# First version of a fused two-block graph-attention kernel: bit-masked fp8 aggregation, software-pipelined by hand across all five engines

A Trainium2 kernel in raw Bass, reviewed for correctness before it was run.

## The reference

~~~python
import numpy as np
import jax
import jax.numpy as jnp
def _softmax(x, axis=-1):
    return jax.nn.softmax(x, axis=axis)
def _gelu(x):
    return jax.nn.gelu(x, approximate=True)
def _silu(x):
    return jax.nn.silu(x)
def _sigmoid(x):
    return jax.nn.sigmoid(x)
def _layernorm(x, axis=-1, eps=1e-05):
    m = jnp.mean(x, axis=axis, keepdims=True)
    v = jnp.var(x, axis=axis, keepdims=True)
    return (x - m) / jnp.sqrt(v + eps)
def _scatter_add(tgt, idx, src, axis=0):
    return tgt.at[idx].add(src)
def _segment_sum(src, seg, n):
    return jax.ops.segment_sum(src, seg, n)
kernel_name = 'mk_adj_preln_d2_adj_r2_16b2fa'
def setup_inputs(seed: int=0):
    np.random.seed(seed)
    _w = jnp.asarray
    def _rec_inputs():
        import jax
        import jax.numpy as jnp
        _gk = jax.random.key(seed)
        x = 0.0002141 + 1 * jax.random.normal(jax.random.fold_in(_gk, 1), (4096, 64), jnp.float32)
        _a = jax.random.bernoulli(jax.random.fold_in(_gk, 2), 0.00195312, (4096, 4096))
        adj = _a.astype(jnp.int32)
        return (x, adj)
    x, adj = _rec_inputs()
    def _L0_gnn_setup():
        import jax, jax.numpy as jnp
        import numpy as np
        N = 6144
        IN_C = 64
        OUT_C = 64
        NEG_INF = -1000000000.0
        key = jax.random.key(seed)
        k1, k2, k3, k4 = jax.random.split(key, 4)
        x = jax.random.normal(k1, (N, IN_C), dtype=jnp.float32)
        edge_index = jax.random.randint(k2, (N, N), 0, 2, dtype=jnp.int32)
        weight_w = jax.random.normal(k3, (IN_C, OUT_C), dtype=jnp.float32) * (1.0 / np.sqrt(IN_C))
        weight_a = jax.random.normal(k4, (2 * OUT_C, 1), dtype=jnp.float32) * (1.0 / np.sqrt(OUT_C))
        bias = jnp.zeros((OUT_C,), dtype=jnp.float32)
        return {'x': x, 'edge_index': edge_index, 'weight_w': weight_w, 'weight_a': weight_a, 'bias': bias}
    _L0_gnn_all = _L0_gnn_setup()
    _L0_gnn_in = {k: v for k, v in _L0_gnn_all.items() if k in ('weight_w', 'weight_a', 'bias')}
    del _L0_gnn_all
    def _L1_gnn_setup():
        import jax, jax.numpy as jnp
        import numpy as np
        N = 2048
        C = 64
        GDEP = 2
        HID = 32
        ALPHA = 0.2
        NEG_INF = jnp.float32(-9000000000000000.0)
        def _gat_layer(h, adj_mask, W_l, lw, lb, a):
            Wh = h @ W_l
            L1, L2 = (lw[:C], lw[C:])
            u = Wh @ L1 @ a
            v = Wh @ L2 @ a
            c = lb @ a
            e = jax.nn.leaky_relu(u + v.T + c, negative_slope=ALPHA)
            scores = jnp.where(adj_mask, e, NEG_INF)
            att = jax.nn.softmax(scores, axis=1)
            return jax.nn.elu(att @ Wh)
        key = jax.random.key(seed)
        ks = jax.random.split(key, 8)
        x = jax.random.normal(ks[0], (N, C), jnp.float32)
        adj = jax.random.randint(ks[1], (N, N), 0, 2, jnp.int32)
        W = jax.random.normal(ks[2], (GDEP, C, C), jnp.float32) / np.sqrt(C)
        lin_w = jax.random.normal(ks[3], (GDEP, 2 * C, HID), jnp.float32) / np.sqrt(2 * C)
        lin_b = jnp.zeros((GDEP, HID), jnp.float32)
        attn = jax.random.normal(ks[4], (GDEP, HID, 1), jnp.float32) / np.sqrt(HID)
        mlp_w = jax.random.normal(ks[5], ((GDEP + 1) * C, C), jnp.float32) / np.sqrt((GDEP + 1) * C)
        mlp_b = jnp.zeros((C,), jnp.float32)
        return dict(x=x, adj=adj, W=W, lin_w=lin_w, lin_b=lin_b, attn=attn, mlp_w=mlp_w, mlp_b=mlp_b)
    _L1_gnn_all = _L1_gnn_setup()
    _L1_gnn_in = {k: v for k, v in _L1_gnn_all.items() if k in ('W', 'lin_w', 'lin_b', 'attn', 'mlp_w', 'mlp_b')}
    del _L1_gnn_all
    return {'x': x, 'adj': adj, 'L0_gnn_weight_w': _L0_gnn_in['weight_w'], 'L0_gnn_weight_a': _L0_gnn_in['weight_a'], 'L0_gnn_bias': _L0_gnn_in['bias'], 'L1_gnn_W': _L1_gnn_in['W'], 'L1_gnn_lin_w': _L1_gnn_in['lin_w'], 'L1_gnn_lin_b': _L1_gnn_in['lin_b'], 'L1_gnn_attn': _L1_gnn_in['attn'], 'L1_gnn_mlp_w': _L1_gnn_in['mlp_w'], 'L1_gnn_mlp_b': _L1_gnn_in['mlp_b']}
def reference(x, adj, L0_gnn_weight_w, L0_gnn_weight_a, L0_gnn_bias, L1_gnn_W, L1_gnn_lin_w, L1_gnn_lin_b, L1_gnn_attn, L1_gnn_mlp_w, L1_gnn_mlp_b):
    import jax
    import jax.numpy as jnp
    def _L0_gnn_ref(x, edge_index, weight_w, weight_a, bias):
        import jax, jax.numpy as jnp
        import numpy as np
        N = 6144
        IN_C = 64
        OUT_C = 64
        NEG_INF = -1000000000.0
        wh = x @ weight_w
        a_src = weight_a[:OUT_C, 0]
        a_dst = weight_a[OUT_C:, 0]
        e = (wh @ a_src)[:, None] + (wh @ a_dst)[None, :]
        e = jax.nn.leaky_relu(e, negative_slope=0.01)
        scores = jnp.where(edge_index > 0, e, NEG_INF)
        attention = jax.nn.softmax(scores, axis=1)
        out = attention @ wh
        return out + bias
    def _L1_gnn_ref(x, adj, W, lin_w, lin_b, attn, mlp_w, mlp_b):
        import jax, jax.numpy as jnp
        import numpy as np
        N = 2048
        C = 64
        GDEP = 2
        HID = 32
        ALPHA = 0.2
        NEG_INF = jnp.float32(-9000000000000000.0)
        def _gat_layer(h, adj_mask, W_l, lw, lb, a):
            Wh = h @ W_l
            L1, L2 = (lw[:C], lw[C:])
            u = Wh @ L1 @ a
            v = Wh @ L2 @ a
            c = lb @ a
            e = jax.nn.leaky_relu(u + v.T + c, negative_slope=ALPHA)
            scores = jnp.where(adj_mask, e, NEG_INF)
            att = jax.nn.softmax(scores, axis=1)
            return jax.nn.elu(att @ Wh)
        mask = adj > 0
        h = x
        outs = [h]
        for i in range(GDEP):
            h = ALPHA * x + (1.0 - ALPHA) * _gat_layer(h, mask, W[i], lin_w[i], lin_b[i], attn[i])
            outs.append(h)
        ho = jnp.concatenate(outs, axis=-1)
        return ho @ mlp_w + mlp_b
    h = jnp.maximum(_layernorm(x, axis=-1), 0.0)
    x = x + _L0_gnn_ref(h, adj, L0_gnn_weight_w, L0_gnn_weight_a, L0_gnn_bias)
    h = jnp.maximum(_layernorm(x, axis=-1), 0.0)
    x = x + _L1_gnn_ref(h, adj, L1_gnn_W, L1_gnn_lin_w, L1_gnn_lin_b, L1_gnn_attn, L1_gnn_mlp_w, L1_gnn_mlp_b)
    return x
_drawn_inputs = setup_inputs
def setup_inputs(seed=0):
    import zlib
    import numpy as np
    out = dict(_drawn_inputs(seed))
    spreads = {'L0_gnn_bias': (0.0, 0.1), 'L1_gnn_lin_b': (0.0, 0.8), 'L1_gnn_mlp_b': (0.0, 0.1)}
    factors = {'L1_gnn_lin_w': 2.978, 'L1_gnn_attn': 2.914}
    for name, (base, spread) in spreads.items():
        noise = np.random.default_rng([zlib.crc32(name.encode()), seed]).standard_normal(out[name].shape)
        drawn = base * np.exp(spread * noise) if base else spread * noise
        out[name] = jnp.asarray(drawn.astype(out[name].dtype))
    for name, factor in factors.items():
        out[name] = (out[name] * factor).astype(out[name].dtype)
    return out
~~~

## The kernel

A first version; none has passed the check yet.

The kernel computes both pre-norm graph-attention blocks (three attention layers) in one launch. It factors exp(leaky_relu(u+v+c)) into per-row and per-column exponentials, so each layer becomes two masked matmuls with fp8 0/1-style masks and a three-way bf16 split of the weighted features. Adjacency is read once and kept as two bits per byte pair of blocks. Each block's epilogue, transpose and projection are interleaved into the groups of the next block, at positions set by constants per layer, so that all engines stay busy.

~~~python
from contextlib import ExitStack
import concourse.bass as bass
from concourse import mybir
F32 = mybir.dt.float32
BF16 = mybir.dt.bfloat16
FP8 = mybir.dt.float8e4
U8 = mybir.dt.uint8
I8 = mybir.dt.int8
U32 = mybir.dt.uint32
I32 = mybir.dt.int32
ALU = mybir.AluOpType
ACT = mybir.ActivationFunctionType
AX = mybir.AxisListType
P = 128
N = 4096
C = 64
E1 = C + 1
HID = 32
T = N // P
BT = 4
BW = BT * P
NB = T // BT
GT = 4
NG = T // GT
GW = GT * BW // 4
PARTS = 3
TSLOTS = 4
STAGES = 4
LAYERS = 3
ALPHA = (0.01, 0.2, 0.2)
SLOTS = (4, 8, 8)
SHIFT = 60.0
EPS = 1e-5
MIX = 0.2
BIT = (0x20, 0x10)
ACT_TILES = ((3, 3), (3, 2), (3, 2))
DVE_AT = (3, 6, 6)
PE_TURN_AT = (5, 5, 5)
PE_PROJ_AT = (6, 6, 6)
ACT_EXP_AT, ACT_TURN_AT, ACT_PROJ_AT = 5, 6, 7
def build(nc, x, adj, bias0, mlp_b, w, wT, a0, lT, attn, lin_b, mlp_w, out):
    x_v = x.rearrange("(p t) c -> p t c", t=T)
    out_v = out.rearrange("(p t) c -> p t c", t=T)
    with ExitStack() as ctx:
        def sb(name, shape, dt):
            return ctx.enter_context(nc.sbuf_tensor(name, shape, dt))
        def sem(name):
            return ctx.enter_context(nc.semaphore(name))
        mask = sb("mask", [P, NB // 2, NG * GW], U32)
        room = sb("room", [P, 8 * 2 * GW + STAGES * 4 * GW - 4 * 2 * GW], U32)
        signs = sb("signs", [P, TSLOTS, GW], U32)
        oddbits = sb("oddbits", [P, GW], U32)
        U = sb("U", [P, N], F32)
        Y = sb("Y", [P, T, 2 * PARTS * E1], BF16)
        Wh = sb("Wh", [P, T, E1], F32)
        X = sb("X", [P, T, C], F32)
        H = sb("H", [P, T, C], F32)
        yf = sb("yf", [P, 2, GT, 2, E1], F32)
        S = sb("S", [P, BT, 2, E1], F32)
        num = sb("num", [P, BT, E1], F32)
        num2 = sb("num2", [P, BT, E1], F32)
        hn = sb("hn", [P, 2, BT, C], F32)
        hT = sb("hT", [C, BW], F32)
        vu = sb("vu", [P, T, 2], F32)
        v = sb("v", [P, T], F32)
        nv = sb("nv", [P, T], F32)
        bd = sb("bd", [P, 2, T], F32)
        ac = sb("ac", [P, 2, T], F32)
        z = sb("z", [P, T], F32)
        az = sb("az", [P, T], F32)
        zm = sb("zm", [P, T], F32)
        vmax = sb("vmax", [P, 1], F32)
        vtop = sb("vtop", [1, 1], F32)
        V = sb("V", [P, 1], F32)
        whsum = sb("whsum", [P, E1], F32)
        mean = sb("mean", [P, E1], F32)
        small = sb("small", [P, 4, T], F32)
        half = sb("half", [P, T], F32)
        ident = sb("ident", [P, P], F32)
        ones = sb("ones", [P, P], F32)
        bias_sb = sb("bias_sb", [P, C], F32)
        mlpb_sb = sb("mlpb_sb", [P, C], F32)
        rhs = sb("rhs", [C, LAYERS, C + 2], F32)
        wub = sb("wub", [C, LAYERS, P], F32)
        avu = sb("avu", [C, LAYERS, 2], F32)
        attn_sb = sb("attn_sb", [HID, 2], F32)
        linb_sb = sb("linb_sb", [HID, 2], F32)
        mlp_sb = sb("mlp_sb", [C, LAYERS, C], F32)
        cc = sb("cc", [P, LAYERS], F32)
        ps = ctx.enter_context(nc.psum_tensor("ps", [P, 2, BT, 512], F32))
        params_in = sem("params_in")
        x_in = sem("x_in")
        adj_in = [sem(f"adj_in{s}") for s in range(STAGES)]
        stored = sem("stored")
        const_ready = sem("const_ready")
        cleared = sem("cleared")
        prep_psum = sem("prep_psum")
        prep_copied = sem("prep_copied")
        dve_step = sem("dve_step")
        var_ready = sem("var_ready")
        rstd_ready = sem("rstd_ready")
        centred = sem("centred")
        squared = sem("squared")
        stage_read = sem("stage_read")
        edges_ready = sem("edges_ready")
        act_signs = sem("act_signs")
        dve_signs = sem("dve_signs")
        neg_ready = sem("neg_ready")
        pos_ready = sem("pos_ready")
        bits_used = sem("bits_used")
        elu_in = sem("elu_in")
        elu_exp = sem("elu_exp")
        h_ready = sem("h_ready")
        turned = sem("turned")
        hT_ready = sem("hT_ready")
        projected = sem("projected")
        wh_ready = sem("wh_ready")
        x_added = sem("x_added")
        x_biased = sem("x_biased")
        part_max = sem("part_max")
        part_max_row = sem("part_max_row")
        top_ready = sem("top_ready")
        top_spread = sem("top_spread")
        exps_in = sem("exps_in")
        bd_ready = sem("bd_ready")
        ac_ready = sem("ac_ready")
        y_product = sem("y_product")
        y_high = sem("y_high")
        y_rest = sem("y_rest")
        y_mid = sem("y_mid")
        y_ready = sem("y_ready")
        whsum_ready = sem("whsum_ready")
        mean_psum = sem("mean_psum")
        mean_ready = sem("mean_ready")
        def slot(s, which):
            return room[:, (2 * s + which) * GW:(2 * s + which + 1) * GW]
        def weights(s, which, j, i):
            at = (j * BT + i) * P
            return slot(s, which).bitcast(FP8)[:, at:at + P]
        def stage(q):
            at = 4 * 2 * GW + q * 4 * GW
            return room[:, at:at + 4 * GW].bitcast(I32)
        def edges(pair, g):
            return mask[:, bass.ds(pair, 1), g * GW:(g + 1) * GW].rearrange("p o w -> p (o w)")
        def urow(pair, u):
            return U[:, bass.ds((2 * pair + u) * BW, BW)]
        def tiles(t, pair, u):
            return t[:, bass.ds((2 * pair + u) * BT, BT)]
        def parts(g0, g1, part):
            return Y[:, g0:g1, :].rearrange("p t (g k c) -> p t g k c", g=2, k=PARTS)[:, :, :, part, :]
        prep = signs[:, :, :].rearrange("p s w -> p (s w)").bitcast(F32)
        wT_sb = prep[0:C, 0:LAYERS * C].rearrange("p (l c) -> p l c", l=LAYERS)
        lT_sb = prep[0:HID, 256:512].rearrange("p (l k c) -> p l k c", l=2, k=2)
        linb_w = prep[0:HID, 512:768].rearrange("p (l c) -> p l c", l=2)
        share = yf[:, :, :, :, :].rearrange("p s t k c -> p (s t k c)")[:, 0:2 * BT * C].rearrange(
            "p (s t c) -> p s t c", s=2, t=BT)
        def squares(t):
            return Y[:, t, 0:2 * C].bitcast(F32)
        def yhat(j, which):
            return Y[:, j, which * PARTS * E1:(which + 1) * PARTS * E1]
        def wide(ap, n):
            return ap.rearrange("p (t o) -> p t o", o=1).broadcast_to([P, ap.shape[1], n])
        def bank(u, b):
            return ps[:, u, b, :]
        def blocks(eng, body):
            body(0, 0)
            body(0, 1)
            with eng.Fori(1, NB // 2) as pair:
                body(pair, 0)
                body(pair, 1)
        def before(pair, u):
            return (pair, 0) if u else (pair - 1, 1)
        def epi(layer, pair, u):
            return (2 * pair + u) + NB * (layer + 1)
        def unit(layer, pair, u, g):
            return (2 * pair + u) * NG + g + layer * NB * NG
        block = ctx.enter_context(nc.Block())
        @block.sync
        def _(sp):
            sp.dma_start(X[:, 0:T // 2, :], x_v[:, 0:T // 2, :]).then_inc(x_in, 16)
            sp.dma_start(X[:, T // 2:T, :], x_v[:, T // 2:T, :]).then_inc(x_in, 16)
            sp.dma_start(rhs[:, :, 0:C], w).then_inc(params_in, 16)
            sp.dma_start(wT_sb[:, :, :], wT).then_inc(params_in, 16)
            sp.dma_start(avu[:, 0, :], a0).then_inc(params_in, 16)
            sp.dma_start(lT_sb[:, :, :, :], lT).then_inc(params_in, 16)
            sp.dma_start(attn_sb[:, :], attn).then_inc(params_in, 16)
            sp.dma_start(linb_sb[:, :], lin_b).then_inc(params_in, 16)
            sp.dma_start(mlp_sb[:, :, :], mlp_w).then_inc(params_in, 16)
            sp.dma_start(bias_sb[:, :], bias0).then_inc(params_in, 16)
            sp.dma_start(mlpb_sb[:, :], mlp_b).then_inc(params_in, 16)
            def load(pair, u):
                for g in range(NG):
                    G = (2 * pair + u) * NG + g
                    if not (isinstance(pair, int) and G < STAGES):
                        sp.wait_ge(stage_read, G - STAGES + 1)
                    sp.dma_start(stage(g % STAGES), adj[bass.ds(G, 1), :, :].rearrange("o p w -> (o p) w")
                                 ).then_inc(adj_in[g % STAGES], 16)
            blocks(sp, load)
            def store(pair, u):
                sp.wait_ge(x_added, epi(1, pair, u) + 1)
                sp.dma_start(out_v[:, bass.ds((2 * pair + u) * BT, BT), :], tiles(X, pair, u)).then_inc(stored, 16)
            blocks(sp, store)
            sp.wait_ge(stored, 16 * NB)
        @block.tensor
        def _(pe):
            pe.wait_ge(params_in, 16 * 9)
            pe.wait_ge(cleared, 4)
            for l in range(2):
                pe.matmul(bank(0, 0)[0:C, 2 * l:2 * l + 1], lT_sb[:, l, 1, :], attn_sb[:, l:l + 1], start=True, stop=True)
                pe.matmul(bank(0, 0)[0:C, 2 * l + 1:2 * l + 2], lT_sb[:, l, 0, :], attn_sb[:, l:l + 1], start=True, stop=True)
                last = pe.matmul(bank(0, 1)[:, l:l + 1], linb_w[:, l, :], attn_sb[:, l:l + 1], start=True, stop=True)
            last.then_inc(prep_psum, 1)
            pe.wait_ge(prep_copied, 1)
            for l in range(LAYERS):
                last = pe.matmul(bank(0, 2)[0:C, 2 * l:2 * l + 2], wT_sb[:, l, :], avu[:, l, :], start=True, stop=True)
            last.then_inc(prep_psum, 1)
            pe.wait_ge(prep_copied, 2)
            pe.wait_ge(const_ready, 1)
            def turn(layer, pair, u):
                e = epi(layer, pair, u)
                pe.wait_ge(h_ready, e + 1)
                if layer < 0 and pair >= 1:
                    pe.wait_ge(wh_ready, e - 1)
                for i in range(BT):
                    h = H[:, (2 * pair + u) * BT + i, :] if layer < 0 else hn[:, u, i, :]
                    last = pe.transpose(bank(u, 0)[0:C, i * P:(i + 1) * P], h, ident[:, :])
                last.then_inc(turned, 1)
            def project(layer, pair, u):
                e = epi(layer, pair, u)
                pe.wait_ge(hT_ready, e + 1)
                for i in range(BT):
                    h = hT[:, i * P:(i + 1) * P]
                    if layer < 2:
                        last = pe.matmul(bank(u, 1)[:, i * (C + 2):(i + 1) * (C + 2)], h, rhs[:, layer + 1, :], start=True, stop=True)
                    if layer >= 0:
                        last = pe.matmul(bank(u, 2)[:, i * C:(i + 1) * C], h, mlp_sb[:, layer, :], start=True, stop=True)
                if layer < 2:
                    last = pe.matmul(bank(u, 3), wub[:, layer + 1, :], hT[:, :], start=True, stop=True)
                last.then_inc(projected, 1)
            for b in range(NB):
                turn(-1, b // 2, b % 2)
                if b:
                    project(-1, (b - 1) // 2, (b - 1) % 2)
            project(-1, NB // 2 - 1, 1)
            for layer in range(LAYERS):
                pe.wait_ge(part_max, layer + 1)
                pe.transpose(bank(1, 0)[0:1, 0:P], vmax[:, :], ident[:, :]).then_inc(part_max_row, 1)
                pe.wait_ge(top_ready, layer + 1)
                pe.matmul(bank(1, 1)[:, 0:1], ones[0:1, :], vtop[:, :], start=True, stop=True).then_inc(top_spread, 1)
                def sums(pair, u, layer=layer):
                    first = isinstance(pair, int)
                    if first and u:
                        pe.wait_ge(mean_ready, layer + 1)
                    if not first:
                        pe.wait_ge(wh_ready, epi(layer, pair, u) - 1)
                    for g in range(NG):
                        G = unit(layer, pair, u, g)
                        if g == PE_TURN_AT[layer] and not (first and not u):
                            turn(layer, *before(pair, u))
                        if g == PE_PROJ_AT[layer] and not (first and not u):
                            project(layer, *before(pair, u))
                        if first and not u:
                            if g == 4:
                                pe.wait_ge(whsum_ready, layer + 1)
                                pe.matmul(bank(1, 2)[:, 0:E1], ones[:, :], whsum[:, :], start=True, stop=True).then_inc(mean_psum, 1)
                            pe.wait_ge(y_ready, layer * NG + g + 1)
                        pe.wait_ge(pos_ready, G + 1)
                        s = g % SLOTS[layer]
                        for jj in range(GT):
                            j = g * GT + jj
                            for i in range(BT):
                                for which in (1, 0):
                                    k = 1 - which
                                    last = pe.matmul(
                                        bank(u, i)[:, k * PARTS * E1:(k + 1) * PARTS * E1],
                                        weights(s, which, jj, i), yhat(j, k),
                                        start=(j == 0 and k == 0), stop=(j == T - 1), skip_group_check=True)
                        last.then_inc(bits_used, 1)
                blocks(pe, sums)
                turn(layer, NB // 2 - 1, 1)
                project(layer, NB // 2 - 1, 1)
        @block.gpsimd
        def _(pool):
            pool.memset(ident[:, :], 0.0).then_inc(cleared, 1)
            pool.memset(ones[:, :], 1.0).then_inc(cleared, 1)
            pool.memset(half[:, :], -0.5).then_inc(cleared, 1)
            pool.wait_ge(cleared, 3)
            pool.affine_select(out=ident[:, :], in_=ident[:, :], compare_op=ALU.not_equal, fill=1.0,
                               base=0, pattern=[[-1, P]], channel_multiplier=1).then_inc(const_ready, 1)
            def rstd(n, a, b):
                pool.wait_ge(var_ready, n + 1)
                pool.tensor_tensor(small[:, 2, a:b], small[:, 1, a:b], half[:, a:b], ALU.pow).then_inc(rstd_ready, 1)
            def all_tiles(t):
                return t[:, :].rearrange("p (o c) -> p o c", o=1).broadcast_to([P, T, C])
            rstd(0, 0, T // 2)
            rstd(1, T // 2, T)
            pool.wait_ge(params_in, 16 * 9)
            pool.tensor_tensor(X[:, :, :], X[:, :, :], all_tiles(bias_sb), ALU.add).then_inc(x_biased, 1)
            for layer in range(LAYERS):
                for g in range(NG):
                    n = layer * NG + g
                    if g == 0:
                        pool.wait_ge(bd_ready, layer + 1)
                        pool.wait_ge(wh_ready, NB * (layer + 1))
                    if n >= 2:
                        pool.wait_ge(y_ready, n - 1)
                    t = slice(g * GT, (g + 1) * GT)
                    for k in range(2):
                        last = pool.tensor_tensor(yf[:, g % 2, :, k, :], Wh[:, t, :], wide(bd[:, k, t], E1), ALU.mult)
                    last.then_inc(y_product, 1)
                def add(pair, u, layer=layer):
                    if layer == 0:
                        rstd(2 + (2 * pair + u), 0, BT)
                    pool.wait_ge(wh_ready, epi(layer, pair, u) + 1)
                    pool.tensor_tensor(tiles(X, pair, u), tiles(X, pair, u), share[:, u, :, :], ALU.add).then_inc(x_added, 1)
                if layer == 1:
                    pool.wait_ge(x_added, NB)
                    pool.tensor_tensor(X[:, :, :], X[:, :, :], all_tiles(mlpb_sb), ALU.add).then_inc(x_biased, 1)
                    pool.wait_ge(x_biased, 2)
                blocks(pool, add)
        @block.scalar
        def _(act):
            def turn_out(layer, pair, u):
                e = epi(layer, pair, u)
                act.wait_ge(turned, e + 1)
                if not (layer < 0 and isinstance(pair, int) and pair == 0 and u == 0):
                    act.wait_ge(projected, e)
                act.copy(hT[:, :], bank(u, 0)[0:C, :]).then_inc(hT_ready, 1)
            def project_out(layer, pair, u):
                act.wait_ge(projected, epi(layer, pair, u) + 1)
                if layer < 2:
                    both = bank(u, 1)[:, 0:BT * (C + 2)].rearrange("p (t c) -> p t c", t=BT)
                    act.copy(tiles(vu, pair, u), both[:, :, C:C + 2])
                    act.copy(tiles(Wh, pair, u)[:, :, 0:C], both[:, :, 0:C])
                    last = act.activation(urow(pair, u), bank(u, 3), ACT.Identity, bias=cc[:, layer + 1:layer + 2])
                if layer >= 0:
                    if not (layer == 0 and isinstance(pair, int) and pair == 0):
                        act.wait_ge(x_added, epi(layer - 1, pair, u) - 1)
                    last = act.copy(share[:, u, :, :], bank(u, 2)[:, 0:BT * C].rearrange("p (t c) -> p t c", t=BT))
                last.then_inc(wh_ready, 1)
            act.wait_ge(centred, 1)
            for n in range(2):
                act.wait_ge(centred, n + 1)
                t = slice(n * T // 2, (n + 1) * T // 2)
                act.activation(squares(t), H[:, t, :], ACT.Square).then_inc(squared, 1)
            act.wait_ge(prep_copied, 2)
            for b in range(NB):
                turn_out(-1, b // 2, b % 2)
                if b:
                    project_out(-1, (b - 1) // 2, (b - 1) % 2)
            project_out(-1, NB // 2 - 1, 1)
            for layer in range(LAYERS):
                act.wait_ge(exps_in, 2 * layer + 1)
                act.activation(bd[:, :, :], bd[:, :, :], ACT.Exp).then_inc(bd_ready, 1)
                act.wait_ge(exps_in, 2 * layer + 2)
                act.activation(ac[:, :, :], ac[:, :, :], ACT.Exp).then_inc(ac_ready, 1)
                def signs_of(pair, u, layer=layer):
                    first = isinstance(pair, int)
                    for g in range(NG):
                        G = unit(layer, pair, u, g)
                        n = layer * NG + g
                        if first and not u:
                            act.wait_ge(y_product, n + 1)
                            act.copy(parts(g * GT, (g + 1) * GT, 0), yf[:, g % 2, :, :, :]).then_inc(y_high, 1)
                        if not (first and not u and g < TSLOTS and layer == 0):
                            act.wait_ge(neg_ready, G - TSLOTS + 1)
                        s8 = signs[:, g % TSLOTS, :].bitcast(I8)
                        for jj in range(ACT_TILES[layer][g % 2]):
                            j = g * GT + jj
                            last = act.activation(s8[:, jj * BW:(jj + 1) * BW], urow(pair, u), ACT.Sign, bias=v[:, j:j + 1])
                        last.then_inc(act_signs, 1)
                        if first and not u:
                            act.wait_ge(y_rest, n + 1)
                            act.copy(parts(g * GT, (g + 1) * GT, 1), yf[:, g % 2, :, :, :]).then_inc(y_mid, 1)
                            continue
                        if layer and g == ACT_EXP_AT:
                            elu(*before(pair, u))
                        if g == ACT_TURN_AT:
                            turn_out(layer, *before(pair, u))
                        if g == ACT_PROJ_AT:
                            project_out(layer, *before(pair, u))
                def elu(pair, u, layer=layer):
                    act.wait_ge(elu_in, (2 * pair + u) + (layer - 1) * NB + 1)
                    act.activation(S[:, :, 0, 0:C], num2[:, :, 0:C], ACT.Exp).then_inc(elu_exp, 1)
                blocks(act, signs_of)
                if layer:
                    elu(NB // 2 - 1, 1)
                turn_out(layer, NB // 2 - 1, 1)
                project_out(layer, NB // 2 - 1, 1)
        @block.vector
        def _(dve):
            chain = [0]
            def link(ins):
                chain[0] += 1
                ins.then_inc(dve_step, 1)
                dve.wait_ge(dve_step, chain[0])
            def steps(base, per, pair, u):
                at = [0]
                def step(ins):
                    at[0] += 1
                    assert at[0] <= per
                    ins.then_inc(dve_step, 1)
                    dve.wait_ge(dve_step, (2 * pair + u) * per + (base + at[0]))
                return step, at
            link(dve.memset(Wh[:, :, C:E1], 1.0))
            link(dve.memset(cc[:, 0:1], 0.0))
            halves = [slice(0, T // 2), slice(T // 2, T)]
            for n, t in enumerate(halves):
                dve.wait_ge(x_in, 16 * (n + 1))
                link(dve.tensor_reduce(small[:, 0, t], X[:, t, :], AX.X, ALU.add))
                link(dve.tensor_scalar(small[:, 0, t], small[:, 0, t], 1.0 / C, None, ALU.mult))
                dve.tensor_tensor(H[:, t, :], X[:, t, :], wide(small[:, 0, t], C), ALU.subtract).then_inc(centred, 1)
            for n, t in enumerate(halves):
                dve.wait_ge(squared, n + 1)
                link(dve.tensor_reduce(small[:, 1, t], squares(t), AX.X, ALU.add))
                dve.tensor_scalar(small[:, 1, t], small[:, 1, t], 1.0 / C, EPS, ALU.mult, ALU.add).then_inc(var_ready, 1)
            for n, t in enumerate(halves):
                dve.wait_ge(rstd_ready, n + 1)
                link(dve.tensor_tensor(H[:, t, :], H[:, t, :], wide(small[:, 2, t], C), ALU.mult))
                dve.tensor_scalar(H[:, t, :], H[:, t, :], 0.0, None, ALU.max).then_inc(h_ready, NB // 2)
            dve.wait_ge(params_in, 16 * 9)
            dve.wait_ge(cleared, 3)
            for l in range(2):
                last = dve.tensor_scalar(linb_w[:, l, :], ones[0:HID, :], linb_sb[:, l:l + 1], None, ALU.mult)
            last.then_inc(cleared, 1)
            dve.wait_ge(prep_psum, 1)
            dve.tensor_copy(avu[:, 1:3, :], bank(0, 0)[0:C, 0:4].rearrange("p (l k) -> p l k", l=2))
            dve.tensor_copy(cc[:, 1:3], bank(0, 1)[:, 0:2]).then_inc(prep_copied, 1)
            dve.wait_ge(prep_psum, 2)
            link(dve.tensor_copy(rhs[:, :, C:C + 2], bank(0, 2)[0:C, 0:6].rearrange("p (l k) -> p l k", l=LAYERS)))
            for l in range(LAYERS):
                last = dve.tensor_scalar(wub[:, l, :], ones[0:C, :], rhs[:, l, C + 1:C + 2], None, ALU.mult)
            last.then_inc(prep_copied, 1)
            for layer in range(LAYERS):
                alpha = ALPHA[layer]
                dve.wait_ge(wh_ready, NB * (layer + 1))
                dve.reduce_max(vmax[:, :], vu[:, :, 0], AX.X).then_inc(part_max, 1)
                dve.tensor_copy(v[:, :], vu[:, :, 0])
                dve.tensor_scalar(nv[:, :], vu[:, :, 0], -1.0, None, ALU.mult)
                dve.wait_ge(part_max_row, layer + 1)
                dve.reduce_max(vtop[:, :], bank(1, 0)[0:1, 0:P], AX.X).then_inc(top_ready, 1)
                dve.wait_ge(top_spread, layer + 1)
                link(dve.tensor_copy(V[:, :], bank(1, 1)[:, 0:1]))
                dve.tensor_scalar(bd[:, 0, :], vu[:, :, 0], V[:, :], SHIFT, ALU.subtract, ALU.add)
                link(dve.tensor_scalar(bd[:, 1, :], vu[:, :, 0], V[:, :], alpha, ALU.subtract, ALU.mult))
                dve.tensor_scalar(bd[:, 1, :], bd[:, 1, :], SHIFT, None, ALU.add).then_inc(exps_in, 1)
                link(dve.tensor_scalar(z[:, :], vu[:, :, 1], cc[:, layer:layer + 1], V[:, :], ALU.add, ALU.add))
                link(dve.tensor_scalar(az[:, :], z[:, :], alpha, None, ALU.mult))
                link(dve.tensor_tensor(zm[:, :], z[:, :], az[:, :], ALU.max))
                dve.tensor_tensor(ac[:, 0, :], z[:, :], zm[:, :], ALU.subtract)
                dve.tensor_tensor(ac[:, 1, :], az[:, :], zm[:, :], ALU.subtract).then_inc(exps_in, 1)
                base = chain[0]
                per = 15 if layer == 0 else 9
                def epilogue(pair, u, layer=layer, base=base, per=per):
                    step, at = steps(base, per, pair, u)
                    dve.wait_ge(bits_used, unit(layer, pair, u, NG - 1) + 1)
                    dve.wait_ge(ac_ready, layer + 1)
                    dve.wait_ge(mean_ready, layer + 1)
                    for k in range(2):
                        last = dve.tensor_reduce(
                            S[:, :, k, :], ps[:, u, :, k * PARTS * E1:(k + 1) * PARTS * E1].rearrange("p t (q c) -> p t c q", q=PARTS),
                            AX.X, ALU.add)
                    step(last)
                    dve.tensor_tensor(num[:, :, :], S[:, :, 0, :], wide(tiles(ac[:, 0, :], pair, u), E1), ALU.mult)
                    step(dve.tensor_tensor(num2[:, :, :], S[:, :, 1, :], wide(tiles(ac[:, 1, :], pair, u), E1), ALU.mult))
                    step(dve.tensor_tensor(num[:, :, :], num[:, :, :], num2[:, :, :], ALU.add))
                    step(dve.tensor_scalar(small[:, 0, 0:BT], num[:, :, C], 0.0, None, ALU.is_equal))
                    step(dve.tensor_tensor(num2[:, :, :], mean[:, :].rearrange("p (o c) -> p o c", o=1).broadcast_to([P, BT, E1]),
                                           wide(small[:, 0, 0:BT], E1), ALU.mult))
                    step(dve.tensor_tensor(num[:, :, :], num[:, :, :], num2[:, :, :], ALU.add))
                    step(dve.reciprocal(small[:, 3, 0:BT], num[:, :, C]))
                    step(dve.tensor_tensor(num[:, :, 0:C], num[:, :, 0:C], wide(small[:, 3, 0:BT], C), ALU.mult))
                    dve.wait_ge(turned, epi(layer, pair, u) - 1)
                    if layer == 0:
                        dve.wait_ge(x_biased, 1)
                        xt = tiles(X, pair, u)
                        step(dve.tensor_tensor(xt, xt, num[:, :, 0:C], ALU.add))
                        step(dve.tensor_reduce(small[:, 0, 0:BT], xt, AX.X, ALU.add))
                        step(dve.tensor_scalar(small[:, 0, 0:BT], small[:, 0, 0:BT], 1.0 / C, None, ALU.mult))
                        step(dve.tensor_tensor(num[:, :, 0:C], xt, wide(small[:, 0, 0:BT], C), ALU.subtract))
                        step(dve.tensor_tensor(num2[:, :, 0:C], num[:, :, 0:C], num[:, :, 0:C], ALU.mult))
                        step(dve.tensor_reduce(small[:, 1, 0:BT], num2[:, :, 0:C], AX.X, ALU.add))
                        dve.tensor_scalar(small[:, 1, 0:BT], small[:, 1, 0:BT], 1.0 / C, EPS, ALU.mult, ALU.add).then_inc(var_ready, 1)
                        dve.wait_ge(rstd_ready, 2 + (2 * pair + u) + 1)
                        step(dve.tensor_tensor(num[:, :, 0:C], num[:, :, 0:C], wide(small[:, 2, 0:BT], C), ALU.mult))
                        dve.tensor_scalar(hn[:, u, :, :], num[:, :, 0:C], 0.0, None, ALU.max).then_inc(h_ready, 1)
                        dve.wait_ge(h_ready, epi(layer, pair, u) + 1)
                        dve.tensor_scalar(tiles(H, pair, u), hn[:, u, :, :], MIX, MIX - 1.0, ALU.mult, ALU.add)
                    else:
                        n = (2 * pair + u) + (layer - 1) * NB
                        dve.tensor_scalar(num2[:, :, 0:C], num[:, :, 0:C], 0.0, None, ALU.min).then_inc(elu_in, 1)
                        dve.wait_ge(elu_exp, n + 1)
                        step(dve.scalar_tensor_tensor(out=num[:, :, 0:C], in0=num[:, :, 0:C], scalar=0.0, in1=S[:, :, 0, 0:C],
                                                      op0=ALU.max, op1=ALU.add))
                        dve.scalar_tensor_tensor(out=hn[:, u, :, :], in0=num[:, :, 0:C], scalar=1.0 - MIX,
                                                 in1=tiles(H, pair, u), op0=ALU.mult, op1=ALU.add).then_inc(h_ready, 1)
                    assert at[0] == per
                def bits(pair, u, layer=layer, epilogue=epilogue):
                    first = isinstance(pair, int)
                    bit = BIT[u] * 0x01010101
                    for g in range(NG):
                        G = unit(layer, pair, u, g)
                        n = layer * NG + g
                        s = g % SLOTS[layer]
                        if first and not u:
                            dve.wait_ge(y_high, n + 1)
                            dve.tensor_tensor(yf[:, g % 2, :, :, :], yf[:, g % 2, :, :, :], parts(g * GT, (g + 1) * GT, 0),
                                              ALU.subtract).then_inc(y_rest, 1)
                        if layer == 0:
                            dve.wait_ge(adj_in[g % STAGES], (2 * pair + u) * 32 + 16 * (g // STAGES + 1))
                            to = oddbits[:, :] if u else edges(pair, g)
                            dve.tensor_scalar(to.bitcast(U8), stage(g % STAGES), 0.0, float(BIT[u]), ALU.is_gt, ALU.mult
                                              ).then_inc(stage_read, 1)
                            dve.wait_ge(stage_read, G + 1)
                            if u:
                                dve.tensor_tensor(edges(pair, g), edges(pair, g), oddbits[:, :], ALU.bitwise_or).then_inc(edges_ready, 1)
                                dve.wait_ge(edges_ready, pair * NG + (g + 1))
                        s8 = signs[:, g % TSLOTS, :].bitcast(U8)
                        for jj in range(ACT_TILES[layer][g % 2], GT):
                            j = g * GT + jj
                            last = dve.tensor_scalar(s8[:, jj * BW:(jj + 1) * BW], urow(pair, u), nv[:, j:j + 1], float(BIT[0] | BIT[1]),
                                                     ALU.is_lt, ALU.mult)
                        last.then_inc(dve_signs, 1)
                        dve.wait_ge(dve_signs, G + 1)
                        dve.wait_ge(act_signs, G + 1)
                        if not (first and not u and g < SLOTS[layer]):
                            dve.wait_ge(bits_used, G - SLOTS[layer] + 1)
                        dve.scalar_tensor_tensor(out=slot(s, 0), in0=edges(pair, g), scalar=bit, in1=signs[:, g % TSLOTS, :],
                                                 op0=ALU.bitwise_and, op1=ALU.bitwise_and).then_inc(neg_ready, 1)
                        dve.wait_ge(neg_ready, G + 1)
                        dve.scalar_tensor_tensor(out=slot(s, 1), in0=edges(pair, g), scalar=bit, in1=slot(s, 0),
                                                 op0=ALU.bitwise_and, op1=ALU.bitwise_xor).then_inc(pos_ready, 1)
                        if first and not u:
                            dve.wait_ge(y_mid, n + 1)
                            dve.tensor_tensor(parts(g * GT, (g + 1) * GT, 2), yf[:, g % 2, :, :, :], parts(g * GT, (g + 1) * GT, 1),
                                              ALU.subtract).then_inc(y_ready, 1)
                            if g == 1:
                                dve.tensor_reduce(whsum[:, :], Wh[:, :, :].rearrange("p t c -> p c t"), AX.X, ALU.add
                                                  ).then_inc(whsum_ready, 1)
                            if g == NG - 1:
                                dve.wait_ge(mean_psum, layer + 1)
                                dve.tensor_copy(mean[:, :], bank(1, 2)[:, 0:E1]).then_inc(mean_ready, 1)
                            continue
                        if g == DVE_AT[layer]:
                            epilogue(*before(pair, u))
                blocks(dve, bits)
                epilogue(NB // 2 - 1, 1)
                chain[0] += per * NB
def kernel(**inputs):
    import numpy as np
    import concourse.bacc as bacc
    from concourse import mybir as mb
    from concourse.bass_utils import run_bass_kernel_spmd
    a = {k: np.asarray(v) for k, v in inputs.items()}
    adj = a["adj"].reshape(P, NB, BT, P, NG, GT).transpose(1, 4, 3, 5, 2, 0).reshape(NB * NG, P, GT * BW)
    w = np.stack([a["L0_gnn_weight_w"], a["L1_gnn_W"][0], a["L1_gnn_W"][1]])
    arrays = {
        "x": a["x"],
        "adj": adj,
        "bias0": np.broadcast_to(a["L0_gnn_bias"], (P, C)),
        "mlp_b": np.broadcast_to(a["L1_gnn_mlp_b"], (P, C)),
        "w": w.transpose(1, 0, 2),
        "wT": w.transpose(2, 0, 1),
        "a0": a["L0_gnn_weight_a"].reshape(2, C)[::-1].T,
        "lT": a["L1_gnn_lin_w"].reshape(2, 2, C, HID).transpose(3, 0, 1, 2),
        "attn": a["L1_gnn_attn"][:, :, 0].T,
        "lin_b": a["L1_gnn_lin_b"].T,
        "mlp_w": a["L1_gnn_mlp_w"].reshape(LAYERS, C, C).transpose(1, 0, 2),
    }
    nc = bacc.Bacc("TRN2", target_bir_lowering=False, num_devices=1)
    sent, args = {}, []
    for name, value in arrays.items():
        value = np.ascontiguousarray(value)
        sent[f"{name}_dram"] = value
        args.append(nc.dram_tensor(f"{name}_dram", value.shape, mb.dt.from_np(value.dtype), kind="ExternalInput").ap())
    out = nc.dram_tensor("out_dram", (N, C), mb.dt.float32, kind="ExternalOutput").ap()
    build(nc, *args, out)
    r = run_bass_kernel_spmd(nc, [sent], core_ids=[0])
    return r.results[0]["out_dram"]
~~~

## The check

The check is the build for the chip, then a run in the instruction-level simulator with its race detector on. The run must end, and the outputs must be finite and agree with the reference within bounds. The ways it can end:

A. it passes
B. a data race: two accesses to the same memory (SBUF, PSUM or DRAM) that nothing orders, a PSUM bank conflict among them
C. a semaphore race: a wait that different increments can meet, or an increment or clear that is not ordered with a wait and can change what the wait sees
D. deadlock or hang: instructions wait on each other for ever, whether the build finds the cycle, the simulator stops, or the run times out
E. NaN or inf turns up in an output or on the way
F. wrong values: finite, but they differ from the reference by more than the check allows
G. a read of memory that was never written or still holds another tile's data, or an access out of bounds
H. the build refuses the kernel: no space, an operand or instruction that the hardware rules do not allow, or a check of the builder such as low-precision accumulation
I. the chip stops the program with an error

## The review, before the run

**Schedule of the trailing block (least trusted).** While block b runs its eight groups, block b-1 is finished at fixed groups. DVE uses `DVE_AT = (3, 6, 6)`, PE uses 5 and 6, and ACT uses `ACT_EXP_AT, ACT_TURN_AT, ACT_PROJ_AT = 5, 6, 7`.

Layer 0 closes:
- DVE runs the epilogue after g=3 with four slots.
- PE turns at 5, and ACT copies at 6 after issuing that group's signs.
- DVE's wait for `bits_used` in g=7 needs only PE's g=3.

Layer 1, block (0,1), is the first block with an ELU:
- `unit(1,0,1,g)` is 72+g. After g=5 ACT has raised `act_signs` to 78.
- It then reaches `if layer and g == ACT_EXP_AT: elu(*before(pair, u))`, which waits for `elu_in` ≥ 1.
- The only increment of `elu_in` is in DVE's epilogue, which DVE calls at the end of g=6 (`if g == DVE_AT[layer]`).
- Inside g=6 DVE first passes `dve.wait_ge(act_signs, G + 1)`, which is 79.
- ACT issues the 79th increment in its g=6, behind the ELU wait.

ACT waits for DVE's epilogue, and DVE waits for ACT's next signs. No other engine increments either semaphore. PE also stops at g=5, in `turn`, with `h_ready` at 16 and 17 wanted. Eight slots free DVE from PE, but not from ACT. The cycle does not depend on timing.

**DMA semaphores.** `adj_in` has one semaphore per stage. Reloads wait for `stage_read` G-3, and the counts (32 per block per stage) match. `params_in` and `stored` are awaited only at their totals.

`x_in` is doubtful. Two loads share it, both are in flight, and DVE waits for 16 before reading the first half. The Trainium skill's "DMA: Bandwidth & Descriptors" says early increments of the second transfer can fill such a count. If the detector does not treat one issuing queue as ordered, it would report this before layer 1.

**PSUM.** All eight banks are used.
- `start=(j == 0 and k == 0)` clears the bank. The k=1 half then overwrites where its bits are clear, which agrees with the skill's PSUM page.
- Reuse by block b waits for `wh_ready` ≥ epi-1, which is block b-2's projection copy.
- The mean and top-value matmuls use bank set 1 before `mean_ready` releases it. Safe.

**SBUF reuse.**
- `prep` over `signs`: released through `prep_copied` 2. Safe.
- `share` over `yf`: Pool finishes every add before the next layer's products. ACT waits for `x_added` of block b-2. Safe.
- Slots 4–7 over stages: used only after layer 0. Safe.
- `hT`, `hn`, `S`, `num2`: ordered by `projected`, `turned`, `elu_in` and `elu_exp`. Safe.
- `U`, `vu`, `Wh`: the next layer's copies come after the block's epilogue. `v` and `nv` are separate copies. Safe.

**Counts.** Epilogue steps number 15 in layer 0 and 9 after it, equal to `per`. `bits_used`, `neg_ready`, `edges_ready` and `rstd_ready` agree over the unrolled pair, the loop and the tail. The store waits for `x_added` ≥ b+17, which is the third add of its block.

**Space.** The SBUF tensors sum to about 211 thousand bytes per partition against about 212,800 usable. This is tight but fits.

**Layout and numerics.**
- The adjacency transpose gives partition = source node and byte = (jj, i, p), as `weights` expects.
- A sign of -1 is 0xFF and +1 is 0x01, so the 0x20 and 0x10 masks pick negatives correctly.
- The two bit scales cancel in the division by the ones column.
- Empty rows take the mean.
- H = 0.2h - 0.8 absorbs the -1 of ELU.

**Build risks.** Unproven here are the mixed fp8/bf16 matmul, `pow` on Pool, and `then_inc(h_ready, NB // 2)`, an increment of 4.

Chances: A 2%, B 4%, C 12%, D 72%, E 1%, F 2%, G 1%, H 5%, I 1%.

Forecast: D

## The result

The version failed with a semaphore race.

~~~text
SemaphoreRace: DVE (I-5105) waits for semaphore $101 x_in >= 16, which can be met by SP (I-52) (incremented it to 16) and also by SP (I-53) (incremented it to 32): on hardware the wait may pass after either.
~~~

## The repair

A later version passed the same check. Against the failing version:

~~~diff
--- before.py
+++ after.py
@@ -37,7 +37,7 @@
 DVE_AT = (3, 6, 6)
 PE_TURN_AT = (5, 5, 5)
 PE_PROJ_AT = (6, 6, 6)
-ACT_EXP_AT, ACT_TURN_AT, ACT_PROJ_AT = 5, 6, 7
+ACT_EXP_AT, ACT_TURN_AT, ACT_PROJ_AT = 6, 6, 7
 def build(nc, x, adj, bias0, mlp_b, w, wT, a0, lT, attn, lin_b, mlp_w, out):
     x_v = x.rearrange("(p t) c -> p t c", t=T)
     out_v = out.rearrange("(p t) c -> p t c", t=T)
@@ -89,7 +89,7 @@
         cc = sb("cc", [P, LAYERS], F32)
         ps = ctx.enter_context(nc.psum_tensor("ps", [P, 2, BT, 512], F32))
         params_in = sem("params_in")
-        x_in = sem("x_in")
+        x_in = [sem("x_in0"), sem("x_in1")]
         adj_in = [sem(f"adj_in{s}") for s in range(STAGES)]
         stored = sem("stored")
         const_ready = sem("const_ready")
@@ -132,6 +132,9 @@
         whsum_ready = sem("whsum_ready")
         mean_psum = sem("mean_psum")
         mean_ready = sem("mean_ready")
+        pe_passed = sem("pe_passed")
+        act_passed = sem("act_passed")
+        dve_passed = sem("dve_passed")
         def slot(s, which):
             return room[:, (2 * s + which) * GW:(2 * s + which + 1) * GW]
         def weights(s, which, j, i):
@@ -177,8 +180,8 @@
         block = ctx.enter_context(nc.Block())
         @block.sync
         def _(sp):
-            sp.dma_start(X[:, 0:T // 2, :], x_v[:, 0:T // 2, :]).then_inc(x_in, 16)
-            sp.dma_start(X[:, T // 2:T, :], x_v[:, T // 2:T, :]).then_inc(x_in, 16)
+            sp.dma_start(X[:, 0:T // 2, :], x_v[:, 0:T // 2, :]).then_inc(x_in[0], 16)
+            sp.dma_start(X[:, T // 2:T, :], x_v[:, T // 2:T, :]).then_inc(x_in[1], 16)
             sp.dma_start(rhs[:, :, 0:C], w).then_inc(params_in, 16)
             sp.dma_start(wT_sb[:, :, :], wT).then_inc(params_in, 16)
             sp.dma_start(avu[:, 0, :], a0).then_inc(params_in, 16)
@@ -221,6 +224,7 @@
                 pe.wait_ge(h_ready, e + 1)
                 if layer < 0 and pair >= 1:
                     pe.wait_ge(wh_ready, e - 1)
+                pe.sem_inc(pe_passed, 1)
                 for i in range(BT):
                     h = H[:, (2 * pair + u) * BT + i, :] if layer < 0 else hn[:, u, i, :]
                     last = pe.transpose(bank(u, 0)[0:C, i * P:(i + 1) * P], h, ident[:, :])
@@ -265,6 +269,7 @@
                                 pe.matmul(bank(1, 2)[:, 0:E1], ones[:, :], whsum[:, :], start=True, stop=True).then_inc(mean_psum, 1)
                             pe.wait_ge(y_ready, layer * NG + g + 1)
                         pe.wait_ge(pos_ready, G + 1)
+                        pe.sem_inc(pe_passed, 1)
                         s = g % SLOTS[layer]
                         for jj in range(GT):
                             j = g * GT + jj
@@ -302,6 +307,8 @@
                     if g == 0:
                         pool.wait_ge(bd_ready, layer + 1)
                         pool.wait_ge(wh_ready, NB * (layer + 1))
+                        if layer:
+                            pool.wait_ge(x_added, NB * layer)
                     if n >= 2:
                         pool.wait_ge(y_ready, n - 1)
                     t = slice(g * GT, (g + 1) * GT)
@@ -364,6 +371,7 @@
                             act.copy(parts(g * GT, (g + 1) * GT, 0), yf[:, g % 2, :, :, :]).then_inc(y_high, 1)
                         if not (first and not u and g < TSLOTS and layer == 0):
                             act.wait_ge(neg_ready, G - TSLOTS + 1)
+                        act.sem_inc(act_passed, 1)
                         s8 = signs[:, g % TSLOTS, :].bitcast(I8)
                         for jj in range(ACT_TILES[layer][g % 2]):
                             j = g * GT + jj
@@ -406,7 +414,7 @@
             link(dve.memset(cc[:, 0:1], 0.0))
             halves = [slice(0, T // 2), slice(T // 2, T)]
             for n, t in enumerate(halves):
-                dve.wait_ge(x_in, 16 * (n + 1))
+                dve.wait_ge(x_in[n], 16)
                 link(dve.tensor_reduce(small[:, 0, t], X[:, t, :], AX.X, ALU.add))
                 link(dve.tensor_scalar(small[:, 0, t], small[:, 0, t], 1.0 / C, None, ALU.mult))
                 dve.tensor_tensor(H[:, t, :], X[:, t, :], wide(small[:, 0, t], C), ALU.subtract).then_inc(centred, 1)
@@ -475,6 +483,7 @@
                         dve.wait_ge(x_biased, 1)
                         xt = tiles(X, pair, u)
                         step(dve.tensor_tensor(xt, xt, num[:, :, 0:C], ALU.add))
+                        dve.sem_inc(dve_passed, 1)
                         step(dve.tensor_reduce(small[:, 0, 0:BT], xt, AX.X, ALU.add))
                         step(dve.tensor_scalar(small[:, 0, 0:BT], small[:, 0, 0:BT], 1.0 / C, None, ALU.mult))
                         step(dve.tensor_tensor(num[:, :, 0:C], xt, wide(small[:, 0, 0:BT], C), ALU.subtract))
~~~

## Which parts matter

Each of these was run through the same check:

- only the part of the repair at lines 40 to 40 (from `ACT_EXP_AT, ACT_TURN_AT, ACT_PROJ_AT = 5, 6, 7`) of the failing version: failed with a semaphore race, as before
- the repair without its part at lines 40 to 40 (from `ACT_EXP_AT, ACT_TURN_AT, ACT_PROJ_AT = 5, 6, 7`) of the failing version: deadlocked ("DeadlockException: Deadlock detected! / simulate(): machine quiescent with 8 timeline(s) still parked — deadlock: /   core 0 I-2086: parked on SemWait { wait: SyncWait { sync_type: semaphore, id: 126, ant_name: Some("h_ready"), wait_mode: sem_ge_imm, wait_value: Some(17), wait_reg: None }, receive_overhead_ns: 12 }")
- the repair without its part at lines 268 to 268 (from `s = g % SLOTS[layer]`) of the failing version: passed the check
- the repair without its part at lines 305 to 367 (from `if n >= 2:`) of the failing version: failed with a data race ("RaceCondition: Single-core race (core 0) / WRITE(yf) without proper synchronization with prior op READ(yf) which is Pool instruction #44, but this WRITE is only synchronized with Pool instructions through #43. / Prior Instruction I-4141 :  PL TensorTensor out=[dt.float32@X_set:R[Pool_tmp_4150][[2048, 128], [1, 256]]] in=[dt.float32@X_set:R[Pool_tmp_4150][[2048, 128], [1, 256]], dt.float32@yf_set+256:[[1040, 128], [1, 256]]] op=AluOpType.add  update:S[x_added]++1")

## Why

**The fault.** SP starts both halves of `x` back to back, and both count on one semaphore:

`sp.dma_start(X[:, 0:T // 2, :], x_v[:, 0:T // 2, :]).then_inc(x_in, 16)`
`sp.dma_start(X[:, T // 2:T, :], x_v[:, T // 2:T, :]).then_inc(x_in, 16)`

Nothing between them waits for the first to land, so both are in flight together. DVE then runs `dve.wait_ge(x_in, 16 * (n + 1))`. For n = 0 this is a wait for 16, followed by a reduction over the first half of `X`.

The 16 is meant to stand for the first load. The Trainium skill's page "DMA: Bandwidth & Descriptors" says a transfer's increment is the sum of contributions from engines that finish independently. Some contributions of the second load can therefore fill the count while part of the first is still missing. The tool says the same: the wait for 16 can be met by I-52, which brings the count to 16, and also by I-53, which brings it to 32. The wait for n = 1 asks for 32, the total of both loads, and is sound.

The other DMA counts avoid the pattern. `params_in` is awaited only at 16 * 9. Each `adj_in` semaphore has one load in flight, because a reload waits for `stage_read`.

**What cures it.** The repair makes `x_in` a list of two semaphores, gives one to each load, and waits with `dve.wait_ge(x_in[n], 16)`. Sixteen is then the total of a single transfer. This is a cure and not a silencing. The split was not run alone. However, the line 40 change alone still failed with a semaphore race, while the repair without line 40 got past that point and deadlocked.

**Two further faults stood behind it.**

The first is a deadlock in layer 1, block (0,1). In code order:
- ACT issues the signs of g = 5, which brings `act_signs` to 78. It then calls `elu`, which waits for `elu_in` >= 1, before the signs of g = 6.
- DVE waits in g = 6 for `act_signs` >= 79, and only afterwards calls the epilogue that increments `elu_in`.

Each waits for what the other does later. PE stands in `turn` with `h_ready` wanted at 17. No other engine waits for that value, because DVE's own waits on `h_ready` end at 16. The run without line 40 printed exactly this wait. `ACT_EXP_AT` = 6 lets ACT issue the 79th increment first.

The second is a race on `yf`. `share` is a view of `yf`. Pool's adds read it, and Pool's products of the next layer write `yf` with no wait that covers the last of those adds. The repair adds `pool.wait_ge(x_added, NB * layer)`. Without the part holding this line the run failed with a data race against a Pool add that reads `yf_set+256`. That offset is the `u = 1` half, since BT * C = 256. The message does not name the writer. Each of ACT's copies into `share` that follows an add already waits for `x_added`, so the code points to Pool's product.

**What is not shown to matter.** Nothing waits on `pe_passed`, `act_passed` or `dve_passed`. The repair without the `pe.sem_inc` at line 268 passed. The `act_passed` increment was removed only together with Pool's wait. The `pe_passed` increment in `turn` and the `dve_passed` increment were not run separately. What these three were for is not settled. The parts for which the code gives a reason are the split of `x_in`, `ACT_EXP_AT` = 6 and Pool's wait; whether these alone pass was not run.

## On a chip

It can do harm: the skill page on DMA says that completion is not FIFO per issuing engine, and reports stale reads on trn2 when two DMAs in flight shared a semaphore. Here DVE could take the row means, and the centred values, from rows of the first half of `X` that had not landed. No run on a chip is shown, so how often it would happen is unknown.

## The review in hindsight

The review named the cause and chose another letter. It wrote that "Two loads share it, both are in flight, and DVE waits for 16 before reading the first half", and that a report would come before layer 1. It then left the outcome to "If the detector does not treat one issuing queue as ordered" and gave C 12%.

How the detector treats one queue is not stated in the page, but the hardware side of that condition could have been settled without a run. The page it cited says that completion is not FIFO per issuing engine and asks for one semaphore per in-flight slot. Since the wait comes long before layer 1, a race that the detector reports on reaching it comes out first, however certain the deadlock was.

The deadlock it traced is real. The repair without line 40 stopped on `h_ready` at 17, the value the review had worked out.

It passed a third fault: "`share` over `yf`: Pool finishes every add before the next layer's products. ACT waits for `x_added` of block b-2. Safe." For Pool this assumed that program order on one engine is enough for the race detector. The code gave a hint: Pool waits for its own adds with `pool.wait_ge(x_added, NB)` before it touches `X` again, and has no such wait before the products write `yf`.

## What to carry to other kernels

For every DMA semaphore, list the transfers that can be in flight on it at the moment of each wait; where nothing between them waits for the earlier one to land, a wait below their total does not say which one landed, even when one engine issued them all in order. Give each in-flight transfer its own semaphore, or wait only for the total. When several faults are found, rank them by when each would be reported, because the first one reported decides the result. Where a buffer is a view of another, look for a semaphore wait between the last read of the one and the first write of the other, also when both are on the same engine.
